# A change to a kernel

A Trainium2 kernel in Tile for eight cores. Each change is traced through the code before it is run; then its result is given, and at the end why.

## The inputs

From the reference program:

~~~python
kernel_name = 'mk_audio_tower_d1_tok_audfeat512_r4_936d05'
~~~

The reference program's inputs, by name, type and shape, before any split over the cores:

~~~text
x: bfloat16 [64, 32, 250]
L0_tok_W_ve: bfloat16 [128, 32]
L0_tok_b_ve: bfloat16 [128]
L0_tok_W_lin: bfloat16 [128, 128]
L0_tok_b_lin: bfloat16 [128]
L0_attn_w_qkv: bfloat16 [384, 128]
L0_attn_w_out: bfloat16 [128, 128]
L0_attn_b_out: bfloat16 [128]
L0_ffn_attn_w: bfloat16 [128, 1]
L0_ffn_attn_b: bfloat16 [1]
L0_ffn_gate_w: bfloat16 [128, 8]
L0_ffn_gate_b: bfloat16 [8]
L0_ffn_w1: bfloat16 [8, 128, 512]
L0_ffn_b1: bfloat16 [8, 512]
L0_ffn_w2: bfloat16 [8, 512, 128]
L0_ffn_b2: bfloat16 [8, 128]
~~~

## The kernel

This version passes the check below. Parts that the changes do not touch are left out, as marked.

~~~python
import math
from contextlib import ExitStack
import numpy as np
import ml_dtypes
import concourse.bass as bass
import concourse.tile as tile
from concourse import mybir
from concourse.libnrt import (
    PhysicalAddress,
    get_dma_mask_from_physical,
    logical_to_physical_core_id,
)
F32 = mybir.dt.float32
BF = mybir.dt.bfloat16
# ... lines 15 to 17 left out
AX = mybir.AxisListType
T = 250
HT = 125
D = 128
NB = 8
NH = 8
# ... lines 24 to 42 left out
def _consts():
# ... lines 44 to 46 left out
    mdt = _smoothing().T
# ... lines 48 to 54 left out
    fk = np.zeros((128, T))
    for j in range(4):
        r = 32 * j + 16
        fq[r] = 1.0
        fk[r] = np.where(q < HT, -q, 0)
# ... lines 60 to 62 left out
        fk[r + 2] = (q >= HT)
        fk[r + 3] = 1.0
# ... lines 65 to 70 left out
    a = np.concatenate([eye, cen, md.reshape(128, 2 * T)], axis=1)
    b = np.concatenate([diag, p[:, None], fq, fk, row0, oc, dadd, np.zeros((128, 1)), bm], axis=1)
    return a.astype(ml_dtypes.bfloat16), b.astype(ml_dtypes.bfloat16)
def op(engine, dur, alloc=None, wait=(), sets=(), free=(), lag=0.0):
    return {engine: dur} if dur else engine, alloc, wait, sets, free, lag
class Scheduler:
    LAT = 0.2
    SELF = 0.13
    WINDOW = 0.05
    def __init__(self, slots):
        self.busy = {e: 0.0 for e in ("PE", "ACT", "DVE", "POOL", "SP")}
        self.events, self.tasks = {}, []
# ... lines 83 to 98 stand in the diff
            if task not in self.tasks:
                self.tasks.append(task)
        except StopIteration:
            if task in self.tasks:
                self.tasks.remove(task)
    def _after(self, point, engine):
        t, e = point
        return t if e is None else t + (self.SELF if e == engine and e != "PE" else 0.0 if e == engine else self.LAT)
    def _start(self, task, engine, _):
        _, alloc, wait, _, _, _ = task[3]
        t = max(self.busy[engine], self._after(task[4], engine))
        for w in wait:
            if w not in self.events:
                return None
            t = max(t, self._after(self.events[w], engine))
        slot = None
        if alloc is not None:
            free = [(self._after(v, engine), k) for k, v in self.slots.items() if k[0] in alloc and v is not None]
            if not free:
                return None
            f, slot = min(free)
            t = max(t, f)
        return t, slot
    def run(self):
        while self.tasks:
            ready = []
            for task in self.tasks:
                for option in task[3][0].items():
                    st = self._start(task, *option)
                    if st is not None:
                        ready.append((st[0] + option[1], st[0], task, st[1], option))
            best = {}
            for r in ready:
                if id(r[2]) not in best or r[0] < best[id(r[2])][0]:
                    best[id(r[2])] = r
            ready = list(best.values())
            first = min(ready, key=lambda r: r[1])
            engine = first[4][0]
            _, t, task, slot, (engine, dur) = min(
                (r for r in ready if r[4][0] == engine and r[1] <= first[1] + self.WINDOW),
                key=lambda r: (r[2][0], r[1]),
            )
            _, _, _, sets, free, lag = task[3]
            self.engine = engine
            end = t + dur
            self.busy[engine] = end
            for name in sets:
                self.events[name] = (end + lag, engine)
            task[4] = (end, engine)
            if slot is not None:
                self.slots[slot] = None
            self.slot = slot
            self._next(task)
            self.slot = None
            for tl in free:
                self.slots[self.slot_of.pop(tl())] = (end, engine)
            yield
def kernel(tc, ins, outs):
    nc = tc.nc
    PE, DVE, ACT, POOL, SP = nc.tensor, nc.vector, nc.scalar, nc.gpsimd, nc.sync
    out = outs[0]
    ca_np, cb_np = _consts()
    ca_d = nc.inline_tensor(ca_np, name="const_a")
    cb_d = nc.inline_tensor(cb_np, name="const_b")
    with ExitStack() as st:
        cp = st.enter_context(tc.sbuf_pool(name="consts", bufs=1))
        wk = st.enter_context(tc.sbuf_pool(name="work", bufs=2))
        ps_sc = st.enter_context(tc.psum_pool(name="ps_sc", bufs=1))
        ps_o = st.enter_context(tc.psum_pool(name="ps_o", bufs=1))
        ps_m = st.enter_context(tc.psum_pool(name="ps_m", bufs=1))
        sch = Scheduler([("sc", 0), ("sc", 1), ("po", 0), ("m", 0), ("m", 1), ("m", 2)])
        psum_of = [("m", i) for i in range(3)]
        pools = {"sc": ps_sc, "po": ps_o, "m": ps_m}
        def mt(shape, dt, name, kinds=("m",)):
            slot = sch.take(kinds, psum_of)
            tl = pools[slot[0]].tile(shape, dt, name=name, tag="%s%d" % slot)
            sch.slot_of[name_of(tl)] = slot
            return tl
        def name_of(tl):
            return id(tl)
        def rel(tl):
# ... lines 180 to 188 stand in the diff
        wlin = cp.tile([128, 128], BF, name="wlin")
# ... lines 190 to 195 stand in the diff
        SP.dma_start(out=cb[:], in_=cb_d[:, :])
        ediag = cb[0:HT, 0:HT]
        fq = cb[:, 126:126 + T]
        fk = cb[:, 126 + T:126 + 2 * T]
        row0 = cb[:, 126 + 2 * T:126 + 3 * T]
# ... lines 201 to 209 stand in the diff
        SP.dma_start(out=aw[:], in_=ins["L0_ffn_attn_w"][:, :])
        gw_b = cp.tile([128, NE], BF, name="gw_b")
        SP.dma_start(out=gw_b[:], in_=ins["L0_ffn_gate_w"][:, :])
        gb_b = cp.tile([128, NE], BF, name="gb_b")
        SP.dma_start(
            out=gb_b[:],
            in_=ins["L0_ffn_gate_b"][:].rearrange("(o e) -> o e", o=1).to_broadcast([128, NE]),
        )
        w2p = cp.tile([128, 4, 256], BF, name="w2p")
        POOL.memset(w2p[:], 0.0)
        wq_p = cp.tile([128, 8, 32], BF, name="wq_p")
        POOL.memset(wq_p[:], 0.0)
        wk_p = cp.tile([128, 8, 32], BF, name="wk_p")
        POOL.memset(wk_p[:], 0.0)
        brow = cp.tile([HT, 256], BF, name="brow")
        NQ = 4
        qpads, vaugs = [], []
        for i in range(NQ):
            qp = cp.tile([128, 2, 2, T], BF, name=f"qpad{i}")
            (POOL if i == 0 else DVE).memset(qp[:], 0.0)
            qpads.append(qp)
            va = cp.tile([HT, 2, NH, 17], BF, name=f"vaug{i}")
            POOL.memset(va[:, :, :, 16:17], 1.0)
            vaugs.append(va)
        gls = [cp.tile([HT, 2, 2, 9], BF, name=f"gl{i}") for i in range(4)]
        for gl in gls:
            POOL.memset(gl[:], 1.0)
        mhalf = cp.tile([HT, 4], F32, name="mhalf")
        POOL.memset(mhalf[:], -0.5)
        b1p = cp.tile([128, 512], BF, name="b1p")
        DVE.memset(b1p[:], 0.0)
        b2p = cp.tile([128, 128], BF, name="b2p")
        DVE.memset(b2p[:], 0.0)
        SP.dma_start(out=b1p[0:NE, :], in_=ins["L0_ffn_b1"][:, :])
        SP.dma_start(out=b2p[0:NE, :], in_=ins["L0_ffn_b2"][:, :])
        NH_BUF = 3
        hbufs = []
        for i in range(NH_BUF):
            hb = cp.tile([128, 4, 256], BF, name=f"hbuf{i}")
            POOL.memset(hb[:, :, T:256], 0.0)
            hbufs.append(hb)
        fqb = cp.tile([128, NB, 2, T], BF, name="fqb")
# ... lines 252 to 306 stand in the diff
            PE.matmul(wo_ps[:], lhsT=wout[:], rhs=ca[:, 0:256], start=True, stop=True)
            yield op("DVE", 0.33, free=[rel(wo_ps)])
            DVE.tensor_copy(wo[:], wo_ps[:])
            yield op("PE", 0.1, alloc="m")
            br_ps = mt([HT, 128], F32, "br_ps")
            PE.matmul(br_ps[:], lhsT=btok[:, 1:2].to_broadcast([128, HT]), rhs=ident, start=True, stop=True)
            yield op("DVE", 0.4, free=[rel(br_ps)])
            DVE.tensor_copy(brow[:].rearrange("p (j o) -> p j o", j=2), br_ps[:].unsqueeze(1).to_broadcast([HT, 2, 128]))
            yield op("POOL", 0.5, sets=["rest"])
            POOL.tensor_copy(awb[:], aw[:].to_broadcast([128, 128]))
            POOL.tensor_copy(gaw[:, 0:NE], gw_b[:])
            POOL.tensor_copy(gaw[:, NE:NE + 1], aw[:])
            POOL.tensor_copy(gb[:], gb_b[:])
            POOL.tensor_copy(iota[:], cb[:, 125:126])
        wv = cp.tile([128, 128], BF, name="wv")
        wo = cp.tile([128, 256], BF, name="wo")
        awb = cp.tile([128, 128], BF, name="awb")
        gaw = cp.tile([128, NE + 1], BF, name="gaw")
# ... lines 325 to 331 stand in the diff
            sq = wk.tile([128, 2, T], BF, name="sq", tag="sq" + own, bufs=2 if own else 4)
            DVE.tensor_tensor(out=sq[:], in0=hc[:], in1=hc[:], op=ALU.mult)
            yield op("PE", 0.2, alloc="m")
            var_ps = mt([HT, 4], F32, "var_ps")
            for i in range(2):
                for c in range(2):
                    PE.matmul(
                        var_ps[:, 2 * i + c:2 * i + c + 1], lhsT=sq[:, i, c * HT:(c + 1) * HT],
                        rhs=onec, start=(i == 0 and c == 0), stop=True, skip_group_check=True,
                    )
            yield op("DVE", 0.07, free=[rel(var_ps)])
            var = wk.tile([HT, 4], F32, name="var", tag="var" + own, bufs=4)
            DVE.tensor_scalar(out=var[:], in0=var_ps[:], scalar1=EPS, scalar2=None, op0=ALU.add)
            yield op("POOL", 0.98)
            rs = wk.tile([HT, 4], BF, name="rs", tag="rs" + own, bufs=4)
            POOL.tensor_tensor(out=rs[:], in0=var[:], in1=mhalf[:], op=ALU.pow)
            yield op("PE", 0.26, alloc="m")
            rb_ps = mt([128, 2, T], F32, "rb_ps")
            for i in range(2):
                for c in range(2):
                    PE.matmul(
                        rb_ps[:, i, c * HT:(c + 1) * HT],
                        lhsT=rs[:, 2 * i + c:2 * i + c + 1].to_broadcast([HT, 128]),
                        rhs=ident[0:HT, 0:HT], start=(i == 0 and c == 0), stop=True, skip_group_check=True,
                    )
            yield op("DVE", 0.59, free=[rel(rb_ps)], sets=sets)
# ... lines 358 to 411 stand in the diff
            mm = cp.tile([HT, 2, 2, 4, 32], BF, name="mm")
            DVE.memset(mm[:], 0.0)
            with tc.For_i(0, 4, 1) as i:
                h_ps = mt([128, 2, T], F32, "h_ps")
                for a in range(2):
                    PE.matmul(h_ps[:, a, :], lhsT=w2p[:, bass.ds(i, 1), 128:256].rearrange("p s o -> p (s o)"),
                              rhs=xs[:, a, :], start=(a == 0), stop=True, skip_group_check=True)
                nx = wk.tile([128, 2, T], BF, name="nx", tag="nx", bufs=1)
                for _ in layernorm(h_ps, bc[:, 0:1], nx, 'x'):
                    pass
                for a in range(2):
                    q_ps = mt([128, 2, T], F32, "q_ps")
                    k_ps = mt([128, 2, T], F32, "k_ps")
                    for g in range(2):
                        PE.matmul(q_ps[:, g, :], lhsT=wq_p[:, 4 * g:4 * g + 4, :].rearrange("p a b -> p (a b)"),
                                  rhs=nx[:, a, :], start=(g == 0), stop=True, skip_group_check=True)
                        PE.matmul(k_ps[:, g, :], lhsT=wk_p[:, 4 * g:4 * g + 4, :].rearrange("p a b -> p (a b)"),
                                  rhs=nx[:, a, :], start=(g == 0), stop=True, skip_group_check=True)
                    qx = wk.tile([128, 2, T], BF, name="qx", tag="qx", bufs=1)
                    DVE.scalar_tensor_tensor(
                        out=qx[:], in0=q_ps[:], scalar=1.0 / (4.0 * DECAY),
# ... lines 433 to 436 left out
                    qp = qpads[0]
                    for j in range(4):
                        DVE.tensor_copy(qp[32 * j:32 * j + 32, :, j % 2, :], qx[32 * j:32 * j + 32, :, :])
                    for g in range(2):
                        for j in range(4):
                            for c in range(2):
                                e_ps = mt([HT, T], F32, "e_ps")
                                rows = slice(64 * (j // 2), 64 * (j // 2) + 64)
                                PE.matmul(e_ps[:], lhsT=qp[rows, g, j % 2, c * HT:(c + 1) * HT], rhs=kx[rows, g, :],
                                          start=True, stop=False, skip_group_check=True)
                                PE.matmul(e_ps[:, c * HT:(c + 1) * HT], lhsT=dadd, rhs=ident[0:HT, 0:HT],
                                          start=False, stop=True, skip_group_check=True)
                                DVE.tensor_reduce(out=mm[:, c, g, j, 19:20], in_=e_ps[:], axis=AX.X, op=ALU.max, negate=True)
                    f_ps = mt([128, 2, T], F32, "f_ps")
                    for g in range(2):
                        for c in range(2):
                            PE.matmul(f_ps[:, g, c * HT:(c + 1) * HT], lhsT=mm[:, c, g].rearrange("p a b -> p (a b)"),
                                      rhs=ident[0:HT, 0:HT], start=(g == 0 and c == 0), stop=True, skip_group_check=True)
                    DVE.tensor_tensor(
                        out=fqb[:, bass.ds(i + 4 * a, 1), :, :].rearrange("p b g t -> p (b g) t"), in0=f_ps[:],
                        in1=fq.unsqueeze(1).to_broadcast([128, 2, T]), op=ALU.add,
                    )
            psum_of = [("m", i) for i in range(3)]
        n1 = [cp.tile([128, 2, T], BF, name=f"n1_{p}") for p in range(NB // 2)]
        n2 = [cp.tile([128, 2, T], BF, name=f"n2_{p}") for p in range(NB // 2)]
        attnT = [cp.tile([128, T], BF, name=f"attnT{b}") for b in range(NB)]
        oh = cp.tile([128, 2, NB], BF, name="oh")
        b1c = cp.tile([128, 4, 2 * NB], F32, name="b1c")
# ... lines 465 to 471 stand in the diff
                PE.matmul(
                    h_ps[:, i, :], lhsT=w2p[:, b % 4, 128:256], rhs=xs[:, b // 4, :],
                    start=(i == 0), stop=True, skip_group_check=True,
                )
            yield from layernorm(h_ps, bc[:, 0:1], n1[p], sets=[("n1", p)])
        q_of, k_of = {}, {}
        def stage_q(b):
            nT = n1[b // 2][:, b % 2, :]
            yield op("PE", 0.26, alloc="m", wait=[("n1", b // 2)] + [("pv", 4 * (b - NQ) + 3)] * (b >= NQ))
            q_ps = mt([128, 2, T], F32, "q_ps")
            for g in range(2):
                PE.matmul(
                    q_ps[:, g, :], lhsT=wq_p[:, 4 * g:4 * g + 4, :].rearrange("p a b -> p (a b)"), rhs=nT,
                    start=(g == 0), stop=True, skip_group_check=True,
                )
            yield op("DVE", 0.59, free=[rel(q_ps)])
            q_sb = wk.tile([128, 2, T], BF, name="q_sb", tag="q_sb", bufs=4)
            DVE.scalar_tensor_tensor(
                out=q_sb[:], in0=q_ps[:], scalar=1.0 / (4.0 * DECAY),
                in1=fqb[:, b, :, :], op0=ALU.mult, op1=ALU.add,
            )
            qp = qpads[b % NQ]
            q_of[b] = qp
            for j in range(4):
                yield op("POOL", 0.54, sets=[("q", b)] if j == 3 else ())
                if b == 0 and j % 2:
                    ACT.copy(qp[32 * j:32 * j + 32, :, j % 2, :], q_sb[32 * j:32 * j + 32, :, :])
                else:
                    POOL.tensor_copy(qp[32 * j:32 * j + 32, :, j % 2, :], q_sb[32 * j:32 * j + 32, :, :])
        def stage_k(b):
            nT = n1[b // 2][:, b % 2, :]
            yield op("PE", 0.26, alloc="m", wait=[("n1", b // 2)] + [("pv", 4 * (b - NQ) + 3)] * (b >= NQ))
            k_ps = mt([128, 2, T], F32, "k_ps")
            for g in range(2):
                PE.matmul(
                    k_ps[:, g, :], lhsT=wk_p[:, 4 * g:4 * g + 4, :].rearrange("p a b -> p (a b)"), rhs=nT,
                    start=(g == 0), stop=True, skip_group_check=True,
                )
            yield op("DVE", 0.59, free=[rel(k_ps)], sets=[("k", b)])
            k_sb = wk.tile([128, 2, T], BF, name="k_sb", tag="k_sb", bufs=5)
            DVE.tensor_tensor(
                out=k_sb[:], in0=k_ps[:], in1=fk.unsqueeze(1).to_broadcast([128, 2, T]), op=ALU.add
            )
            k_of[b] = k_sb
        def stage_v(b):
            nT = n1[b // 2][:, b % 2, :]
            va = vaugs[b % NQ]
            yield op("PE", 0.13, alloc="m", wait=[("n1", b // 2)] + [("pv", 4 * (b - NQ) + 3)] * (b >= NQ))
            v_ps = mt([HT, 2, 128], F32, "v_ps")
            for c in range(2):
                PE.matmul(
                    v_ps[:, c, :], lhsT=nT[:, c * HT:(c + 1) * HT], rhs=wv[:],
                    start=(c == 0), stop=True, skip_group_check=True,
                )
            yield op("DVE", 0.33, free=[rel(v_ps)], sets=[("v", b)])
            DVE.tensor_copy(va[:, :, :, 0:16], v_ps[:].rearrange("p c (h d) -> p c h d", h=8))
        outs_ps = {}
        def attention(t):
            b, c, g = t // 4, t // 2 % 2, t % 2
            on_pe = c == 1 and g == 1
            yield op("PE", 0.66 if on_pe else 0.4, alloc=("sc",),
                     wait=[("q", b), ("k", b)] + [("score", t - 1)] * (t > 0), sets=[("score", t)])
            qp, k_sb, va = q_of[b], k_of[b], vaugs[b % NQ]
            sc = mt([128, 2, 512], F32, "sc", ("sc",))
            for jj in range(2):
                rows = slice(64 * jj, 64 * jj + 64)
                PE.matmul(
                    sc[0:HT, jj, 0:500], lhsT=k_sb[rows, g, c * HT:(c + 1) * HT],
                    rhs=qp[rows, g, :, :].rearrange("p a t -> p (a t)"),
                    start=True, stop=not on_pe, skip_group_check=True,
                )
            if on_pe:
                for jj in range(2):
                    PE.matmul(
                        sc[0:HT, jj, 0:500].rearrange("p (a t) -> p a t", a=2)[:, :, c * HT:(c + 1) * HT],
                        lhsT=ident[0:HT, 0:HT], rhs=dadd.unsqueeze(1).to_broadcast([HT, 2, HT]),
                        start=False, stop=True, skip_group_check=True,
                    )
            yield op("ACT", 0.884, free=[rel(sc)], wait=[("exp", t - 1)] * (t > 0), sets=[("exp", t)])
            pt = wk.tile([HT, 4, T], BF, name="pt", tag="pt", bufs=8)
            ACT.activation(
                pt[:].rearrange("p (a j) t -> p a (j t)", a=2), sc[0:HT, :, 0:500], ACTF.Exp, scale=DECAY
            )
            if not on_pe:
                yield op({"DVE": 0.33, "POOL": 1.1}, None)
                (DVE if sch.engine == "DVE" else POOL).tensor_tensor(
                    out=pt[:, :, c * HT:(c + 1) * HT], in0=pt[:, :, c * HT:(c + 1) * HT],
                    in1=ediag.unsqueeze(1).to_broadcast([HT, 4, HT]), op=ALU.mult,
                )
            yield op("PE", 0.21, alloc=("po",) if t % 4 == 0 else None, wait=[("v", b)] + [("pv", t - 1)] * (t > 0),
                     sets=[("pv", t)])
            if t % 4 == 0:
                outs_ps[b] = mt([128, 2, NH, 17], F32, "po", ("po",))
            po = outs_ps[b]
            for j in range(4):
                h = 4 * g + j
                for qc in range(2):
                    PE.matmul(
                        po[:, qc, h, :], lhsT=pt[:, j, 122 * qc:122 * qc + 128], rhs=va[:, c, h, :],
                        start=(c == 0 and g == 0 and j == 0 and qc == 0), stop=(c == 1),
                        skip_group_check=True,
                    )
        def attn_out(b):
            yield op("DVE", 0.165, wait=[("pv", 4 * b + 3)])
            po = outs_ps.pop(b)
# ... lines 577 to 593 left out
        def stage_max(p):
            yield op("PE", 0.26, alloc="m", wait=[("n2", p)])
# ... lines 596 to 602 left out
        def stage_post(p):
            yield op("PE", 0.52, alloc="m", wait=[("at", 2 * p), ("at", 2 * p + 1), "rest"])
# ... lines 605 to 619 left out
            g_sb = gls[p]
            DVE.tensor_copy(g_sb[:, :, :, 0:8], gs_ps[:, :, :, 0:8])
            yield op("DVE", 0.07, wait=[("mx", p)], free=[rel(gs_ps)])
# ... lines 623 to 644 left out
            bs = [b0, b0 + 1]
# ... lines 646 to 672 left out
        def loads(p):
            for b in (2 * p, 2 * p + 1):
                for k in range(2):
                    yield op("SP", 1.3, wait=[("idx", p)], sets=[("w", b, k)], lag=2.2)
# ... lines 677 to 686 left out
        def stage_hot(p):
            n, b0 = 2, 2 * p
            yield op("DVE", 0.07, wait=[("idx", p)])
# ... lines 690 to 718 left out
        def ffn(u):
            b, k = u // 2, u % 2
            p = b // 2
            nT = n2[p][:, b % 2, :]
            w1k = w1s[2 * b + k]
            yield op("PE", 1.03 if k == 0 and b < 4 else 0.52, alloc=("sc",), wait=[("n2", p), ("w", b, k), ("oh", p), ("score", 4 * NB - 1)]
# ... lines 725 to 735 left out
            if on_pe:
                yield op("ACT", 0.93, wait=before, sets=[("gelu", u)], free=[rel(h_ps)])
# ... lines 738 to 741 left out
            elif k == 0:
                yield op("DVE", 1.1, wait=[("b1", p)], free=[rel(h_ps)])
# ... lines 744 to 750 left out
                yield op("ACT", 0.93, wait=before, sets=[("gelu", u)])
                ACT.activation(h_sb[:, :, 0:T], hb[:], ACTF.Gelu)
            else:
                yield op("ACT", 1.41, wait=before + [("b1", p)], free=[rel(h_ps)], sets=[("gelu", u)])
# ... lines 755 to 757 left out
        def ffn_out(u):
            b, k = u // 2, u % 2
            h_sb = hbufs[u % NH_BUF]
            yield op("PE", 0.7, alloc=("po", "m") if k == 0 else None, wait=[("gelu", u)] + [("out", u - 1)] * (u > 0),
                     sets=[("out", u)])
# ... lines 763 to 773 left out
        def combine(b):
            p = b // 2
            yield op("ACT", 0.48, wait=[("out", 2 * b + 1)], free=[lambda: name_of(ys[b])], sets=[("eo", b)])
# ... lines 777 to 779 left out
            yield op("POOL", 0.5, wait=[("gts", p)])
# ... lines 781 to 784 left out
            yield op("DVE", 0.4, wait=[("res", b)], free=[lambda: name_of(res[b])])
# ... lines 786 to 797 left out
        def residual(b):
            yield op("PE", 0.27, alloc="m", wait=[("out", 2 * b + 1)], sets=[("res", b)])
            r_ps = mt([HT, 2, 128], F32, "r1_ps")
            for j in range(2):
                PE.matmul(r_ps[:, j, :], lhsT=xs[:, b // 4, j::2], rhs=w2p[:, b % 4, 0:128],
                          start=(j == 0), stop=False, skip_group_check=True)
                PE.matmul(r_ps[:, j, :], lhsT=attnT[b][:, j::2], rhs=wo[:, 0:128],
                          start=False, stop=True, skip_group_check=True)
            res[b] = r_ps
        RN = [2, 2, 1, 1, 1, 1]
        R0 = [sum(RN[:r]) for r in range(len(RN))]
        o_sb = [cp.tile([HT, n, 256], BF, name=f"o_sb{r}") for r, n in enumerate(RN)]
        gath = [cp.tile([HT, 8, n, 256], BF, name=f"gath{r}") for r, n in enumerate(RN)]
        out_v = out[:, :, :].rearrange("(r b) (p j) o -> p r b (j o)", r=8, j=2)
        def round_of(b):
            return max(r for r in range(len(RN)) if R0[r] <= b)
        with tc.collective(
            replica_groups=[list(range(8))], shared_outs=[g[:] for g in gath], sems=len(RN)
        ) as cc:
            E = mybir.EngineType
# ... lines 818 to 852 stand in the diff
                for b in range(1, NB):
                    sch.add(4 * b - QL, stage_q(b))
                    sch.add(4 * b - KL, stage_k(b))
                    sch.add(4 * b - VL, stage_v(b))
                for t in range(4 * NB):
                    sch.add(t, attention(t))
                for b in range(NB):
                    sch.add(4 * b + AL, attn_out(b))
                for p in range(NB // 2):
                    sch.add(PP[p], stage_post(p))
                    sch.add(PP[p], stage_max(p))
                for u in range(2 * NB):
                    sch.add(30 + u, ffn(u))
                    sch.add(32 + u, ffn_out(u))
                for b in range(NB):
                    sch.add(32 + 2 * b, combine(b))
                    sch.add(32 + 2 * b, residual(b))
                for _ in sch.run():
# ... lines 871 to 903 left out
~~~

## The check

Each version is built for the chip and then run in the instruction-level simulator with its race detector on. The run must end, and the outputs must be finite and agree with the reference within bounds. A version can fail by a data race, a semaphore race, a deadlock, NaN or inf, wrong values, a read of memory that it has not written, or a refusal by the build. The simulator fills memory that was never written with NaN and refuses most reads of bytes that still belong to an earlier tile. Tile gives a tile its slot at its first write; tiles of one tag take their slots in the order in which the code first writes them, while other ready work may be reordered; a deadlock over slots is found when the kernel is built.

## Change 1, to the kernel above

~~~diff
--- before.py
+++ after.py
@@ -83,16 +83,12 @@
         self.slots = {s: (0.0, None) for s in slots}
         self.slot, self.slot_of, self.turn = None, {}, 0
     def take(self, kind, fallback):
-        if self.slot is not None and self.slot[0] in kind:
+        if self.slot is not None:
             return self.slot
         self.turn += 1
         return fallback[self.turn % len(fallback)]
-    def add(self, prio, gen, want=None):
-        task = [prio, len(self.tasks), gen, want, (0.0, None)]
-        if want is None:
-            self._next(task)
-        else:
-            self.tasks.append(task)
+    def add(self, prio, gen, point=(0.0, None)):
+        self._next([prio, len(self.tasks), gen, None, point])
     def _next(self, task):
         try:
             task[3] = next(task[2])
@@ -180,9 +176,10 @@
             return lambda: name_of(tl)
         nc.scalar.preload_act_table_set("exp_and_others")
         x_sb = cp.tile([128, 2, T], BF, name="x_sb")
-        SP.dma_start(out=x_sb[:], in_=ins["x"][:, :, :].rearrange("(g b) c t -> (b c) g t", g=2))
+        for g in range(2):
+            SP.dma_start(out=x_sb[:, g, :], in_=ins["x"][4 * g:4 * g + 4, :, :].rearrange("b c t -> (b c) t"))
         ca = cp.tile([128, 256 + 2 * T], BF, name="ca")
-        ACT.dma_start(out=ca[:], in_=ca_d[:, :])
+        ACT.dma_start(out=ca[:, 0:256], in_=ca_d[:, 0:256])
         ident = ca[:, 0:128]
         cen = ca[:, 128:256]
         mdt = ca[:, 256:].rearrange("p (c t) -> p c t", c=2)
@@ -190,6 +187,10 @@
         ACT.dma_start(out=wlin[:], in_=ins["L0_tok_W_lin"][:, :])
         wve = cp.tile([128, 32], BF, name="wve")
         ACT.dma_start(out=wve[:], in_=ins["L0_tok_W_ve"][:, :])
+        ACT.dma_start(out=ca[:, 256:], in_=ca_d[:, 256:])
+        bcol = cp.tile([128, 3], BF, name="bcol")
+        for i, nm in enumerate(["L0_tok_b_ve", "L0_tok_b_lin", "L0_attn_b_out"]):
+            SP.dma_start(out=bcol[:, i:i + 1], in_=ins[nm][:].rearrange("(p o) -> p o", o=1))
         wqkv = cp.tile([128, 3, 128], BF, name="wqkv")
         SP.dma_start(out=wqkv[:], in_=ins["L0_attn_w_qkv"][:, :].rearrange("(i o) h -> o i h", i=3))
         cb = cp.tile([128, 126 + 3 * T + 2 + HT + 1 + 128], BF, name="cb")
@@ -201,9 +202,6 @@
         dadd = cb[0:HT, 126 + 3 * T + 2:126 + 3 * T + 2 + HT]
         bmask = cb[:, 126 + 3 * T + 3 + HT:]
         onec = cb[:, 126 + 3 * T:126 + 3 * T + 1]
-        bcol = cp.tile([128, 3], BF, name="bcol")
-        for i, nm in enumerate(["L0_tok_b_ve", "L0_tok_b_lin", "L0_attn_b_out"]):
-            SP.dma_start(out=bcol[:, i:i + 1], in_=ins[nm][:].rearrange("(p o) -> p o", o=1))
         wout = cp.tile([128, 128], BF, name="wout")
         SP.dma_start(out=wout[:], in_=ins["L0_attn_w_out"][:, :])
         aw = cp.tile([128, 1], BF, name="aw")
@@ -252,55 +250,69 @@
         POOL.tensor_copy(fqb[:].rearrange("p b g t -> p (b g) t"), fq.unsqueeze(1).to_broadcast([128, 2 * NB, T]))
         w1s = [cp.tile([128, 512], BF, name=f"w1s{i}") for i in range(2 * NB)]
         w2s = [cp.tile([128, 4, 128], BF, name=f"w2s{i}") for i in range(2 * NB)]
-        xT_ps = mt([HT, 2, 2, 128], BF, "xT_ps")
-        for g in range(2):
+        any_bank = ("m", "po")
+        xT = cp.tile([HT, 2, 2, 128], BF, name="xT")
+        xs = cp.tile([128, 2, T], BF, name="xs")
+        wl = cp.tile([128, 256], BF, name="wl")
+        wve4 = cp.tile([128, 4, 32], BF, name="wve4")
+        btok = cp.tile([128, 2], BF, name="btok")
+        bc = cp.tile([128, 2], F32, name="bc")
+        def prep_x(g):
+            yield op("PE", 0.22, alloc=any_bank, wait=[("dma", f"x{g}"), ("dma", "ident")])
+            xT_ps = mt([HT, 2, 128], BF, "xT_ps")
             for c in range(2):
-                PE.transpose(xT_ps[:, c, g, :], x_sb[:, g, c * HT:(c + 1) * HT], ident)
-        xT = cp.tile([HT, 2, 2, 128], BF, name="xT")
-        ACT.copy(xT[:], xT_ps[:])
-        for i, dst in enumerate([wq_p, wk_p]):
-            t_ps = mt([128, 128], F32, "wt_ps")
-            PE.matmul(t_ps[:], lhsT=wqkv[:, i, :], rhs=ident, start=True, stop=True)
-            DVE.tensor_copy(dst[:, :, 0:16], t_ps[:].rearrange("p (h d) -> p h d", h=8))
-        wl_ps = mt([128, 256], F32, "wl_ps")
-        PE.matmul(wl_ps[:], lhsT=wlin[:], rhs=ca[:, 0:256], start=True, stop=True)
-        wl = cp.tile([128, 256], BF, name="wl")
-        DVE.tensor_copy(wl[:], wl_ps[:])
-        wve4 = cp.tile([128, 4, 32], BF, name="wve4")
-        DVE.tensor_copy(wve4[:], wve[:].unsqueeze(1).to_broadcast([128, 4, 32]))
-        xs_ps = mt([128, 2, T], F32, "xs_ps")
-        for g in range(2):
+                PE.transpose(xT_ps[:, c, :], x_sb[:, g, c * HT:(c + 1) * HT], ident)
+            yield op("ACT", 0.27, free=[rel(xT_ps)])
+            ACT.copy(xT[:, :, g, :], xT_ps[:])
+            yield op("PE", 0.42, alloc=any_bank, wait=[("dma", "mdt")])
+            xs_ps = mt([128, T], F32, "xs_ps")
             for c in range(2):
-                PE.matmul(
-                    xs_ps[:, g, :], lhsT=xT[:, c, g, :], rhs=mdt[0:HT, c, :],
-                    start=(g == 0 and c == 0), stop=(c == 1), skip_group_check=True,
-                )
-        xs = cp.tile([128, 2, T], BF, name="xs")
-        ACT.copy(xs[:], xs_ps[:])
-        w2_ps = mt([128, 256], F32, "w2_ps")
-        PE.matmul(w2_ps[:], lhsT=wve4[:].rearrange("p a b -> p (a b)"), rhs=wl[:], start=True, stop=True)
-        for s in range(4):
-            if s < 2:
-                DVE.tensor_copy(w2p[32 * s:32 * s + 32, s, :], w2_ps[32 * s:32 * s + 32, :])
-            else:
-                ACT.copy(w2p[32 * s:32 * s + 32, s, :], w2_ps[32 * s:32 * s + 32, :])
+                PE.matmul(xs_ps[:], lhsT=xT[:, c, g, :], rhs=mdt[0:HT, c, :], start=(c == 0), stop=(c == 1))
+            yield op("ACT", 0.27, free=[rel(xs_ps)], sets=[("xs", g)])
+            ACT.copy(xs[:, g, :], xs_ps[:])
+        def prep_w():
+            yield op("PE", 0.22, alloc=any_bank, wait=[("dma", "wlin"), ("dma", "ident")])
+            wl_ps = mt([128, 256], F32, "wl_ps")
+            PE.matmul(wl_ps[:], lhsT=wlin[:], rhs=ca[:, 0:256], start=True, stop=True)
+            yield op("DVE", 0.33, free=[rel(wl_ps)], sets=["wl"])
+            DVE.tensor_copy(wl[:], wl_ps[:])
+        def prep_w2():
+            yield op("DVE", 0.1, wait=[("dma", "wve")])
+            DVE.tensor_copy(wve4[:], wve[:].unsqueeze(1).to_broadcast([128, 4, 32]))
+            yield op("PE", 0.22, alloc=any_bank, wait=["wl"])
+            w2_ps = mt([128, 256], F32, "w2_ps")
+            PE.matmul(w2_ps[:], lhsT=wve4[:].rearrange("p a b -> p (a b)"), rhs=wl[:], start=True, stop=True)
+            def part(q, last):
+                yield op("ACT" if q % 2 else "DVE", 0.3, sets=[("w2p", q)], wait=[("w2p", 2)] * last,
+                         free=[rel(w2_ps)] * last)
+                (ACT.copy if q % 2 else DVE.tensor_copy)(w2p[32 * q:32 * q + 32, q, :], w2_ps[32 * q:32 * q + 32, :])
+            sch.events["w2"] = (sch.busy["PE"], "PE")
+            for q in range(4):
+                sch.add(q // 2 * 5, part(q, q == 3), point=sch.events["w2"])
         def prep_bias():
+            yield op("PE", 0.1, alloc=any_bank, wait=["wl", ("dma", "bcol")])
             bt_ps = mt([128, 4], F32, "bt_ps")
             PE.matmul(bt_ps[:, 0:1], lhsT=wl[:, 0:128], rhs=bcol[:, 0:1], start=True, stop=False, skip_group_check=True)
             PE.matmul(bt_ps[:, 0:1], lhsT=ident, rhs=bcol[:, 1:2], start=False, stop=True, skip_group_check=True)
             PE.matmul(bt_ps[:, 1:2], lhsT=wl[:, 0:128], rhs=bcol[:, 0:1], start=False, stop=False, skip_group_check=True)
             PE.matmul(bt_ps[:, 1:2], lhsT=ident, rhs=bcol[:, 1:2], start=False, stop=False, skip_group_check=True)
             PE.matmul(bt_ps[:, 1:2], lhsT=ident, rhs=bcol[:, 2:3], start=False, stop=True, skip_group_check=True)
+            yield op("DVE", 0.07, free=[rel(bt_ps)])
             DVE.tensor_copy(btok[:], bt_ps[:, 0:2])
+            yield op("PE", 0.05, alloc=any_bank)
             bc_ps = mt([128, 2], F32, "bc_ps")
             PE.matmul(bc_ps[:], lhsT=cen, rhs=btok[:], start=True, stop=True)
+            yield op("DVE", 0.07, free=[rel(bc_ps)], sets=["bc"])
             DVE.tensor_copy(bc[:], bc_ps[:])
-        btok = cp.tile([128, 2], BF, name="btok")
-        bc = cp.tile([128, 2], F32, name="bc")
-        def prep_v():
+        def prep_qk(i):
+            yield op("PE", 0.11, alloc=any_bank, wait=[("dma", "wqkv"), ("dma", "ident")])
             t_ps = mt([128, 128], F32, "wt_ps")
-            PE.matmul(t_ps[:], lhsT=wqkv[:, 2, :], rhs=ident, start=True, stop=True)
-            DVE.tensor_copy(wv[:], t_ps[:])
+            PE.matmul(t_ps[:], lhsT=wqkv[:, i, :], rhs=ident, start=True, stop=True)
+            yield op("DVE", 0.2, free=[rel(t_ps)], sets=[("wqk", i)])
+            if i == 2:
+                DVE.tensor_copy(wv[:], t_ps[:])
+            else:
+                DVE.tensor_copy((wq_p, wk_p)[i][:, :, 0:16], t_ps[:].rearrange("p (h d) -> p h d", h=8))
         def prep_rest():
             yield op("PE", 0.15, alloc="m")
             wo_ps = mt([128, 256], F32, "wo_ps")
@@ -325,7 +337,7 @@
         gb = cp.tile([128, NE], F32, name="gb")
         iota = cp.tile([128, 1], F32, name="iota")
         def layernorm(src_ps, bias_col, dst, own='', sets=()):
-            yield op("ACT", 0.56, free=[rel(src_ps)])
+            yield op("ACT", 0.56, free=[rel(src_ps)], wait=["bc"])
             hc = wk.tile([128, 2, T], BF, name="hc", tag="hc" + own, bufs=2 if own else 5)
             ACT.activation(hc[:], src_ps[:, :, :], ACTF.Identity, bias=bias_col)
             yield op("DVE", 0.33)
@@ -358,54 +370,59 @@
             DVE.tensor_tensor(out=dst[:], in0=hc[:], in1=rb_ps[:, :, :], op=ALU.mult)
         flag = cp.tile([1, 1], U32, name="flag")
         def guard_check():
-            gm = []
-            for w_p in (wq_p, wk_p):
+            gm, bs = [None, None], [None, None]
+            def first(i):
+                yield op("PE", 0.22, alloc=any_bank, wait=[("wqk", i)])
                 g_ps = mt([128, 2, 128], F32, "gm_ps")
                 for g in range(2):
-                    w = w_p[:, 4 * g:4 * g + 4, :].rearrange("p a b -> p (a b)")
+                    w = (wq_p, wk_p)[i][:, 4 * g:4 * g + 4, :].rearrange("p a b -> p (a b)")
                     PE.matmul(g_ps[:, g, :], lhsT=w, rhs=w, start=(g == 0), stop=True, skip_group_check=True)
-                g_sb = wk.tile([128, 2, 128], BF, name="gm", tag="gm")
-                DVE.tensor_tensor(out=g_sb[:], in0=g_ps[:], in1=bmask.unsqueeze(1).to_broadcast([128, 2, 128]), op=ALU.mult)
-                gm.append(g_sb)
-            yield 1
-            bs = []
-            for x, y in ((0, 1), (1, 0)):
+                yield op("DVE", 0.33, free=[rel(g_ps)], sets=[("gm", i)], wait=[("dma", "cb")])
+                gm[i] = wk.tile([128, 2, 128], BF, name="gm", tag="gm")
+                DVE.tensor_tensor(out=gm[i][:], in0=g_ps[:], in1=bmask.unsqueeze(1).to_broadcast([128, 2, 128]), op=ALU.mult)
+            def second(i):
+                yield op("PE", 0.22, alloc=any_bank, wait=[("gm", 0), ("gm", 1)])
                 b_ps = mt([128, 2, 128], F32, "gb_ps")
                 for g in range(2):
-                    PE.matmul(b_ps[:, g, :], lhsT=gm[x][:, g, :], rhs=gm[y][:, g, :],
+                    PE.matmul(b_ps[:, g, :], lhsT=gm[i][:, g, :], rhs=gm[1 - i][:, g, :],
                               start=(g == 0), stop=True, skip_group_check=True)
-                b_sb = wk.tile([128, 2, 128], BF, name="gB", tag="gB")
-                ACT.copy(b_sb[:], b_ps[:])
-                bs.append(b_sb)
-            yield 1
-            b2_ps = []
-            for x, y in ((1, 0), (0, 1)):
-                b_ps = mt([128, 2, 128], F32, "gb2_ps")
-                for g in range(2):
-                    PE.matmul(b_ps[:, g, :], lhsT=bs[x][:, g, :], rhs=bs[y][:, g, :],
-                              start=(g == 0), stop=True, skip_group_check=True)
-                b2_ps.append(b_ps)
+                yield op("ACT", 0.27, free=[rel(b_ps)], sets=[("gB", i)])
+                bs[i] = wk.tile([128, 2, 128], BF, name="gB", tag="gB")
+                ACT.copy(bs[i][:], b_ps[:])
+            for i in range(2):
+                sch.add(3, first(i))
+                sch.add(3, second(i))
+            yield op("PE", 0.22, alloc=any_bank, wait=[("gB", 0), ("gB", 1)])
+            c_ps = mt([128, 2, 128], F32, "gc_ps")
+            for g in range(2):
+                PE.matmul(c_ps[:, g, :], lhsT=bs[1][:, g, :], rhs=bs[0][:, g, :],
+                          start=(g == 0), stop=True, skip_group_check=True)
+            yield op("ACT", 0.27, free=[rel(c_ps)])
             b2 = wk.tile([128, 2, 128], F32, name="gB2", tag="gB2", bufs=1)
-            ACT.copy(b2[:], b2_ps[0][:])
-            yield 1
+            ACT.copy(b2[:], c_ps[:])
+            yield op("PE", 0.22, alloc=any_bank)
+            d_ps = mt([128, 2, 128], F32, "gd_ps")
+            for g in range(2):
+                PE.matmul(d_ps[:, g, :], lhsT=bs[0][:, g, :], rhs=bs[1][:, g, :],
+                          start=(g == 0), stop=True, skip_group_check=True)
+            yield op("DVE", 0.47, free=[rel(d_ps)])
             rows = wk.tile([128, 2], F32, name="rows", tag="rows", bufs=1)
             prod = wk.tile([128, 2, 128], F32, name="prod", tag="prod", bufs=1)
             for g in range(2):
-                DVE.scalar_tensor_tensor(out=prod[:, g, :], in0=b2[:, g, :], scalar=1.0, in1=b2_ps[1][:, g, :],
+                DVE.scalar_tensor_tensor(out=prod[:, g, :], in0=b2[:, g, :], scalar=1.0, in1=d_ps[:, g, :],
                                          op0=ALU.mult, op1=ALU.mult, accum_out=rows[:, g:g + 1])
             hm = wk.tile([128, 4], F32, name="hm", tag="hm", bufs=1)
             DVE.tensor_copy(hm[:], bmask[:, 0::32])
-            yield 1
+            yield op("PE", 0.1, alloc=any_bank)
             tr_ps = mt([1, 2, 4], F32, "tr_ps")
             for g in range(2):
                 PE.matmul(tr_ps[:, g, :], lhsT=rows[:, g:g + 1], rhs=hm[:], start=(g == 0), stop=True, skip_group_check=True)
-            yield 1
+            yield op("DVE", 0.07, free=[rel(tr_ps)])
             ok = wk.tile([1, 8], F32, name="ok", tag="ok", bufs=1)
             DVE.tensor_scalar(out=ok[:], in0=tr_ps[:].rearrange("p g h -> p (g h)"), scalar1=(4.0 * LIMIT / D) ** 8,
                               scalar2=None, op0=ALU.is_le)
-            okm = wk.tile([1, 1], F32, name="okm", tag="okm", bufs=1)
-            DVE.tensor_reduce(out=okm[:], in_=ok[:], axis=AX.X, op=ALU.min)
-            DVE.tensor_scalar(out=flag[:], in0=okm[:], scalar1=-1.0, scalar2=1.0, op0=ALU.mult, op1=ALU.add)
+            yield op("DVE", 0.07, sets=["flag"])
+            DVE.tensor_reduce(out=flag[:], in_=ok[:], axis=AX.X, op=ALU.min)
         def true_row_max():
             nonlocal psum_of
             psum_of = [("sc", i) for i in range(2)]
@@ -465,7 +482,7 @@
         gts = cp.tile([128, NB, 2], F32, name="gts")
         idx = cp.tile([128, NB, 8], U32, name="idx")
         def stage_ln1(p):
-            yield op("PE", 0.26, alloc="m")
+            yield op("PE", 0.26, alloc="m", wait=[("w2p", 2 * p % 4), ("w2p", 2 * p % 4 + 1), ("xs", p // 2)])
             h_ps = mt([128, 2, T], F32, "h_ps")
             for i in range(2):
                 b = 2 * p + i
@@ -818,35 +835,34 @@
             with tc.manual_schedule(engines={E.Activation, E.PE, E.DVE, E.Pool, E.SP}):
                 pending = []
                 QL, KL, VL, LL, AL, PP = 6, 5, 3, 16, 2, [14, 20, 26, 28]
-                def step(gen, n=1):
-                    for _ in range(n):
-                        want = next(gen, None)
-                    return want
-                ln0, ln1, gc = stage_ln1(0), stage_ln1(1), guard_check()
-                step(gc)
-                prep_bias()
-                step(ln0, 3)
-                step(gc)
-                step(ln0, 2)
-                step(gc)
-                step(ln0, 2)
-                step(ln1, 3)
-                step(gc, 2)
-                step(ln0, 1)
-                prep_v()
-                step(ln1, 1)
-                step(gc, 9)
-                step(ln0, 2)
-                want = step(ln1, 2)
-                unsafe = nc.values_load(flag[0:1, 0:1], min_val=0, max_val=1)
-                with tc.If(unsafe > 0):
+                for name, at in {"x0": 2.5, "ident": 2.7, "x1": 3.1, "wlin": 3.3, "wve": 3.4, "mdt": 3.8,
+                                 "bcol": 3.6, "wqkv": 4.4, "cb": 5.0}.items():
+                    sch.events["dma", name] = (at, None)
+                sch.busy.update(DVE=2.2, POOL=8.5, ACT=1.6)
+                sch.add(0, prep_x(0))
+                sch.add(0, prep_w())
+                sch.add(0, prep_w2())
+                sch.add(0, prep_bias())
+                sch.add(2, prep_x(1))
+                for i in range(3):
+                    sch.add(3 + i, prep_qk(i))
+                sch.add(0, stage_ln1(0))
+                sch.add(6, stage_ln1(1))
+                sch.add(3, guard_check())
+                for _ in sch.run():
+                    if all(e in sch.events for e in ("flag", ("n1", 0), ("wqk", 2))):
+                        break
+                safe = nc.values_load(flag[0:1, 0:1], min_val=0, max_val=1)
+                with tc.If(safe < 1):
                     true_row_max()
                 for gen in (stage_q(0), stage_k(0), stage_v(0)):
-                    step(gen, 9)
-                sch.add(0, ln1, want)
-                for name, at in (("n1", 0), 0.0), (("q", 0), 1.8), (("k", 0), 1.2), (("v", 0), 1.6):
-                    sch.events[name] = (at, None)
-                sch.busy["DVE"] = sch.busy["ACT"] = sch.busy["POOL"] = 1.4
+                    for _ in gen:
+                        pass
+                now = max(sch.events["flag"][0], sch.events["n1", 0][0]) + 0.6
+                for e in sch.busy:
+                    sch.busy[e] = max(now + (1.4 if e in ("DVE", "ACT", "POOL") else 0.4), sch.busy[e])
+                for name, at in (("q", 0), 1.8), (("k", 0), 1.2), (("v", 0), 1.6):
+                    sch.events[name] = (now + at, None)
                 sch.add(8, prep_rest())
                 for p in (2, 3):
                     sch.add(8 * p - LL, stage_ln1(p))
~~~

### Trace

1. The hunks in order.
 - `take` drops the kind test. `add` loses `want`, gains `point`, and always runs the generator to its first yield.
 - `x_sb` loads as two DMAs, `ca` as two DMAs, and the `bcol` loads move earlier.
 - Preparation becomes tasks: `prep_x`, `prep_w`, `prep_w2` with `part`, `prep_bias`, `prep_qk`. They may use tags m0 to m2 and po0.
 - `layernorm` waits for "bc".
 - `guard_check` becomes tasks; `flag` is now the min itself.
 - `stage_ln1` waits for w2p parts and xs.
 - The start-up is a `sch.run()` left by `break`, then the If on `safe < 1`, then stages q, k and v of batch 0 emitted directly.

2. The split loads. `ins["x"][4*g:4*g+4]` flattened by "(b c)" gives 128 rows of 250, which are the old rows for that g. `ca[:, 0:256]` and `ca[:, 256:]` cover the old columns. `bcol` is written ahead of `prep_bias`. All bytes have a writer earlier in the code.

3. Does code emitted by the scheduler keep every write ahead of its read in code order? `run` sets the events, then `_next` emits that step's code. A waiter is chosen in a later pass, so an event implies an emitted writer. The readers:
 - `stage_ln1(p)` reads w2p slots 2p%4 and 2p%4+1: p=0 gives 0,1; p=1 gives 2,3; p=2 gives 0,1; p=3 gives 2,3. It reads `xs[:, p//2]`. The waits name exactly these.
 - `bc[:, 0:1]` is covered by `wait=["bc"]`.
 - `prep_bias` and the w2 matmul wait for "wl"; `wve4` is the earlier step of the same task.
 - `first(i)` waits for ("wqk", i), `second` for both gm, and the main guard for both gB.

4. Slots of `w2_ps`. Four parts read it and only part 3 frees it. Part 3 has `wait=[("w2p", 2)]`. Part 2 follows part 0 on DVE, both starting from the same point with priorities 5 and 0. Part 1 is ready on ACT before part 3. So all four reads are emitted before the slot returns. `part` allocates nothing in its first step, so the nested `add` during a held `self.slot` takes no tile.

5. The simplified `take`. `self.slot` is set only around `_next` of a task that allocated, and is None at the generator's yield. After `break` it is None, so direct code falls back to `psum_of`. po0 is reachable for early tiles, all at most one bank: `xs_ps` is 1000 bytes, `gm_ps` 1024.

6. The largest question: can a tile still be open at the break? Stages q, k and v take three consecutive fallback turns, thus m0, m1 and m2. An m tile whose reader is emitted later would block on PE the one of `q_ps`, `k_ps` and `v_ps` that takes its tag; with that reader on DVE behind that stage's own copy, this is a deadlock. Only `stage_ln1(1)` could hold one, since the other tasks end before "flag", n1 0 and wqk 2 or at early times.

7. The model run by hand.
 - x0 on PE at 2.70 (m0), x1 at 3.10 (m1), wl at 3.32 (m2), its copy ending at 4.07.
 - xs0 at 3.80 takes po0. W2 at 4.27 takes m0, and bias at 4.49 takes m1. xs1 follows in m2. A tie at 4.27 may put xs1 before W2, shifting things by a few tenths.
 - bc is set at 5.63. h_ps of ln 0 starts near 5.68, `first(0)` at 5.94, the remaining wqkv products at 6.16 and 6.27.
 - h_ps of ln 1 starts at 6.90, `first(1)` near 7.16, `second` at 8.11 and 8.33.
 - POOL is busy until 8.5, so pow of ln 0 ends at 9.48 and pow of ln 1 at 10.46.

8. The end of the model run. `c_ps` starts at 9.27 and its ACT copy ends at 9.96. `rb_ps` of ln 0 runs 9.68 to 9.94, and n1 0 on DVE 10.14 to 10.73. `d_ps` starts at 10.16. `rb_ps` of ln 1 starts at 10.66 and is open. The DVE product step runs 10.73 to 11.20. The candidates then are ln 1's final DVE multiply at 11.20 and `tr_ps` at 11.40; the earlier start is chosen, and it frees `rb_ps`. The two flag steps come after 11.7. A shift of a few tenths does not put the flag between 10.66 and 11.2. At the break no m tile is open.

9. What the If body and direct stages read: `true_row_max` needs both xs halves and all w2p slots. The break names neither, but xs1 is emitted near 5.2 and part 3 near 5.6, long before the flag. wq_p and wk_p are implied by the guard. `wv` is covered by ("wqk", 2), and `btok` for `prep_rest` by "bc". The If body uses sc0 and sc1, which no early task allocates.

10. The flag. `ok` holds 1.0 or 0.0 from is_le, and min into U32 yields 1 or 0 within `max_val=1`. `tc.If(safe < 1)` inverts the old `unsafe > 0` correctly. Is a reduce from F32 into U32 legal? It is an SBUF operand on VectorE. The Trainium skill's VectorE page gives fp32 internal compute with integers exact below 2^24, so 0 and 1 are exact; a min accumulates nothing.

11. Guard arithmetic: `c_ps` is bs[1].T·bs[0] and `d_ps` is bs[0].T·bs[1], the old pairs (1,0) and (0,1). Tags gm and gB have two buffers for two tiles each. DVE takes `b2` from SBUF and `d_ps` from PSUM, one PSUM input, which the skill's PSUM page allows.

12. PSUM: `xT_ps` is BF16, with 128-element transposes starting at 0 and 256 bytes, so the pairs are whole words, the case the PSUM page calls right. `xs_ps` opens with start on c=0 alone in its bank. `bt_ps` keeps a single start in its bank, the second column overwriting where bits are clear.

13. Second `run`. Nothing is left over, `busy` is raised past `now`, and batch 0's events are reset. A slot freed in the model always has its reader emitted, so per-engine order stays acyclic.

14. Weighing: no fault was found. The riskiest new access is `q_ps` taking an m tag after the `break`; it is closed by the last `layernorm` step's `free=[rel(rb_ps)]`, which the model places before "flag". The F32 to U32 min is a smaller risk. The forecast is a pass.

Verdict before the run: it passes the check (chance of passing: 83 in 100).

### Result

The version deadlocked.

~~~text
concourse.bass_interp.DeadlockException: Deadlock detected!
Tile v_ps_627 (needed by I-628, InstMatmult from kernel.py::539) is waiting for a slot of tag 'm2' of pool 'ps_m' (bufs=1); all of that tag's slots are held by rb_ps_385.
If the tiles on a line above must be live at the same time, raise bufs= for their tag or give some of them another tag.
Core 0, ins I-629, InstMatmult from kernel.py::539 deadlocked waiting for instruction I-628, InstMatmult from kernel.py::539 to start in instruction I-629
Core 0, ins I-630, InstTensorCopy from kernel.py::544 deadlocked waiting for instruction I-628, InstMatmult from kernel.py::539 to complete in instruction I-630
Core 0, ins I-630, InstTensorCopy from kernel.py::544 deadlocked waiting for instruction I-629, InstMatmult from kernel.py::539 to complete in instruction I-630
Core 0, ins I-632, InstMatmult from kernel.py::500 deadlocked waiting for instruction I-629, InstMatmult from kernel.py::539 to start in instruction I-632
Core 0, ins I-633, InstMatmult from kernel.py::500 deadlocked waiting for instruction I-632, InstMatmult from kernel.py::500 to start in instruction I-633
Core 0, ins I-635, InstMatmult from kernel.py::523 deadlocked waiting for instruction I-633, InstMatmult from kernel.py::500 to start in instruction I-635
Core 0, ins I-636, InstMatmult from kernel.py::523 deadlocked waiting for instruction I-635, InstMatmult from kernel.py::523 to start in instruction I-636
Core 0, ins I-638, InstTensorScalarPtr from kernel.py::506 deadlocked waiting for instruction I-632, InstMatmult from kernel.py::500 to complete in instruction I-638
Core 0, ins I-638, InstTensorScalarPtr from kernel.py::506 deadlocked waiting for instruction I-633, InstMatmult from kernel.py::500 to complete in instruction I-638
Core 0, ins I-638, InstTensorScalarPtr from kernel.py::506 deadlocked waiting for instruction I-630, InstTensorCopy from 
~~~

## Trying a fix

Step 6 found the fault; step 8 closed it wrongly. The `break` left `rb_ps_385` of `stage_ln1(1)` in 'm2', so `v_ps_627` (I-628) cannot start, and its copy I-630 stands ahead of the last `layernorm` multiply on DVE. The break must require that every slot is free.

~~~diff
--- before.py
+++ after.py
@@ -851,5 +851,5 @@
                 sch.add(3, guard_check())
                 for _ in sch.run():
-                    if all(e in sch.events for e in ("flag", ("n1", 0), ("wqk", 2))):
+                    if None not in sch.slots.values() and all(e in sch.events for e in ("flag", ("n1", 0), ("wqk", 2))):
                         break
                 safe = nc.values_load(flag[0:1, 0:1], min_val=0, max_val=1)
~~~

`run` marks a held slot None until the step that reads the tile last has been emitted, so the new test places the reader of `rb_ps` before `q_ps`, `k_ps` and `v_ps`. If the test never holds, the run ends with its tasks, all tiles read. No tile or byte is added. The remaining risk is a fault that the deadlock hid, in the If body, the U32 flag or the second run; a pass is likely. Chance of passing: 84 in 100.

The patched version passed the check.

The run confirms that requiring free slots at the `break` ends the deadlock; the patched version was not run on a chip. It cures the fault. Where the old test left `rb_ps` open, the new one puts the second layernorm's last multiply ahead of the If. "The break must require that every slot is free" is too strong: the direct stages take m tags, and the If body takes sc tags, which no early task takes, so free m slots suffice. Those stages still allocate without asking `self.slots`.

## Why change 1 failed

With `bufs=1` per tag, a tile holds its tag until its last reader is done. Each engine keeps the code order under `tc.manual_schedule`. Code that takes a tag outside the model is therefore safe if that reader is emitted first, and deadlocks if the reader stands behind work that waits for the new tile. Here the reader is a DVE multiply behind I-630, and I-630 waits for I-628, which waits for the slot. The rule comes from the code and the message. Before the change, `step(ln1, 1)` and `want = step(ln1, 2)` parked `ln1` with `var_ps` already read and `rb_ps` not yet allocated.

On a chip. The build stops while the instructions are being ordered, so no program exists and nothing reaches a chip.

The trace in hindsight. Step 6 asked the right question, and step 8 answered it from a hand-timed order. Step 7 had remarked that "A tie at 4.27 may put xs1 before W2"; xs1 could start at 4.22, exactly `WINDOW` earlier, so the choice hung on rounding. "A shift of a few tenths does not put the flag between 10.66 and 11.2" was never worked out, and the run shows that the `break` came before the second layernorm's last multiply.

The break condition itself names nothing that waits for that multiply. Step 13's "Nothing is left over" is false for the same reason. Its "A slot freed in the model always has its reader emitted" does not help the direct stages, which never ask whether a slot is free. Step 8's "At the break no m tile is open" is false, since the message shows `rb_ps_385` in 'm2'. So is step 13's conclusion that the per-engine order "stays acyclic". Step 14 repeats the error when it says that the model places the freeing step of `rb_ps` before "flag".

To carry over. When a loop that places tiles by a model is left early and the next code takes single-buffer tags without asking the model, check that the exit condition implies, for every open tile in those tags, that its reader is already emitted, or that the reader cannot stand behind work that waits for the new tile. A hand-timed order with a tie or a narrow margin does not close that question.
